# A change to a kernel

A Trainium2 kernel in raw Bass. Each change is traced through the code before it is run; then its result is given, and at the end why.

## The inputs

From the reference program:

~~~python
kernel_name = 'mk_seq_preln_d1_jaxref_r4_f7f46e'
_drawn_inputs = setup_inputs
def setup_inputs(seed: int=0):
    np.random.seed(seed)
    _w = jnp.asarray
    def _L0_attn_setup():
        import jax, jax.numpy as jnp
        import numpy as np
        B, S, D, N = (16, 512, 256, 16)
        key = jax.random.key(seed)
        ks = jax.random.split(key, 8)
        sc = lambda d: 1.0 / np.sqrt(d)
        return {'x': jax.random.normal(ks[0], (B, S, D), jnp.float32), 'WA': jax.random.normal(ks[1], (N, D), jnp.float32) * sc(D), 'WB': jax.random.normal(ks[2], (N, D), jnp.float32) * sc(D), 'WC': jax.random.normal(ks[3], (D, N), jnp.float32) * sc(N), 'WD': jax.random.normal(ks[4], (D, D), jnp.float32) * sc(D), 'bD': jax.random.normal(ks[5], (D,), jnp.float32) * 0.01, 'Wg': jax.random.normal(ks[6], (D, D), jnp.float32) * sc(D), 'bg': jax.random.normal(ks[7], (D,), jnp.float32) * 0.01}
    _L0_attn_in = _L0_attn_setup()
    def _L0_ffn_setup():
        import jax, jax.numpy as jnp
        import numpy as np
        B, S, H = (2, 512, 256)
        E, K, F_EXP, F_SHARED = (16, 2, 128, 256)
        key = jax.random.key(seed)
        ks = jax.random.split(key, 9)
        sc = 1.0 / np.sqrt(H)
        scf = 1.0 / np.sqrt(F_EXP)
        scfs = 1.0 / np.sqrt(F_SHARED)
        return {'x': jax.random.normal(ks[0], (B, S, H), dtype=jnp.float32), 'router_w': jax.random.normal(ks[1], (H, E), dtype=jnp.float32) * sc, 'gate_w': jax.random.normal(ks[2], (E, H, F_EXP), dtype=jnp.float32) * sc, 'up_w': jax.random.normal(ks[3], (E, H, F_EXP), dtype=jnp.float32) * sc, 'down_w': jax.random.normal(ks[4], (E, F_EXP, H), dtype=jnp.float32) * scf, 'shared_gate_w': jax.random.normal(ks[5], (H, F_SHARED), dtype=jnp.float32) * sc, 'shared_up_w': jax.random.normal(ks[6], (H, F_SHARED), dtype=jnp.float32) * sc, 'shared_down_w': jax.random.normal(ks[7], (F_SHARED, H), dtype=jnp.float32) * scfs}
    _L0_ffn_in = _L0_ffn_setup()
    _d = {'L0_attn_x': _L0_attn_in['x'], 'L0_attn_WA': _L0_attn_in['WA'], 'L0_attn_WB': _L0_attn_in['WB'], 'L0_attn_WC': _L0_attn_in['WC'], 'L0_attn_WD': _L0_attn_in['WD'], 'L0_attn_bD': _L0_attn_in['bD'], 'L0_attn_Wg': _L0_attn_in['Wg'], 'L0_attn_bg': _L0_attn_in['bg'], 'L0_ffn_router_w': _L0_ffn_in['router_w'], 'L0_ffn_gate_w': _L0_ffn_in['gate_w'], 'L0_ffn_up_w': _L0_ffn_in['up_w'], 'L0_ffn_down_w': _L0_ffn_in['down_w'], 'L0_ffn_shared_gate_w': _L0_ffn_in['shared_gate_w'], 'L0_ffn_shared_up_w': _L0_ffn_in['shared_up_w'], 'L0_ffn_shared_down_w': _L0_ffn_in['shared_down_w']}
    _x0 = _d['L0_attn_x']
    _d['L0_attn_x'] = jax.random.normal(jax.random.fold_in(jax.random.key(seed), 1), (16, 512, 256), dtype=_x0.dtype)
    del _x0
    return _d
def setup_inputs(seed=0):
    import zlib
    import numpy as np
    out = dict(_drawn_inputs(seed))
    spreads = {}
    factors = {'L0_attn_bD': 7.758, 'L0_attn_bg': 8.0}
    for name, (base, spread) in spreads.items():
        noise = np.random.default_rng([zlib.crc32(name.encode()), seed]).standard_normal(out[name].shape)
        drawn = base * np.exp(spread * noise) if base else spread * noise
        out[name] = jnp.asarray(drawn.astype(out[name].dtype))
    for name, factor in factors.items():
        out[name] = (out[name] * factor).astype(out[name].dtype)
    return out
~~~

## The kernel

This version passes the check below. Parts that the changes do not touch are left out, as marked.

~~~python
from contextlib import ExitStack
import concourse.bass as bass
from concourse import mybir
ALU = mybir.AluOpType
ACT = mybir.ActivationFunctionType
AX_X = mybir.AxisListType.X
F32 = mybir.dt.float32
F32R = mybir.dt.float32r
BF16 = mybir.dt.bfloat16
I32 = mybir.dt.int32
U32 = mybir.dt.uint32
P = 128
EPS = 1e-5
RSQRT_SEED = 1597463007.0
def preln_gated_scan_and_routed_experts(nc, x, wa_t, wb_t, wc_t, wgd_t, bias, router_w, gate_w, up_w, down_w,
                                        shared_gu, shared_down, out):
    B, S, D = x.shape
    N = wa_t.shape[1]
    E = router_w.shape[1]
    F = gate_w.shape[2]
    TOP = 2
    T = B * S
    KC = D // P
    J = S // P
    REGION = T + P
    ROWS = E // 2 * REGION
    HALF = 2 * (-(-(T // P + E - 1) // 8) * 4)
    PAIRS = HALF
    TILES = 2 * PAIRS
    GU = KC * 2 * F
    NOWHERE = 2 ** 30
    W = 16
    SLOTS = 4
    RING = 8
    META0, H2, META1, ROW = D, D + 4, 2 * D + 4, 2 * D + 8
    assert D == KC * P and F == P and D == 2 * F and E == B and E % 2 == 0 and GU == 2 * D and B == 16
    assert HALF <= P and HALF % 8 == 0 and SLOTS * J == 2 * RING
    best_rows = nc.dram_tensor("best_rows", (ROWS, META1), F32, kind="Internal").ap()
    second_rows = nc.dram_tensor("second_rows", (ROWS, ROW - H2), F32, kind="Internal").ap()
    sums = nc.dram_tensor("sums", (ROWS, D), F32, kind="Internal").ap()
    x_blocks = x.rearrange("b (j p) d -> p b j d", p=P)
    out_rows = out.rearrange("b s d -> (b s) d")
    with ExitStack() as ctx:
        def sb(name, shape, dt=F32):
            return ctx.enter_context(nc.sbuf_tensor(name, shape, dt))
        def psum(name, shape, dt=F32):
            return ctx.enter_context(nc.psum_tensor(name, shape, dt))
        def sem(name):
            return ctx.enter_context(nc.semaphore(name))
        ring = sb("ring", [P, SLOTS * J, ROW])
# ... lines 51 to 54 left out
        tile_no = sb("tile_no", [P, 1])
        ones = sb("ones", [P, P], BF16)
        chosen_sum = sb("chosen_sum", [P, J, TOP, E], BF16)
        slot0 = sb("slot0", [P, 2, J], I32)
        result_row = sb("result_row", [P, J], I32)
        starts = sb("starts", [1, TOP * P], I32)
        weights_at = sb("weights_at", [1, TILES], I32)
# ... lines 62 to 71 left out
        def sb_a(name, shape, dt=F32):
            return part_a.enter_context(nc.sbuf_tensor(name, shape, dt))
# ... lines 74 to 83 left out
        x_c = sb_a("x_c", [P, 2, D])
        gate_t = sb_a("gate_t", [P, 2, D])
# ... lines 86 to 94 left out
        raw2 = sb_a("raw2", [P, J, 6])
# ... lines 96 to 109 left out
        placed = sb_a("placed", [P, J, TOP, E])
        below = sb_a("below", [P, J, E + 1])
        under = sb_a("under", [P, J, E + 1])
        odds = sb_a("odds", [P, J, E + 1])
        odds_sum = sb_a("odds_sum", [P, J])
        part_a.close()
        late = raw_w[:].rearrange("q e w -> q (e w)")
        def staged(b, size, at=0):
            return late[:, b * 4 * D + at:b * 4 * D + at + size]
        bias_f, bias_rest = staged(0, 2 * D), staged(0, 2 * D, 2 * D)
# ... lines 120 to 134 left out
        target = sb("target", [P, RING, 2], I32)
# ... lines 136 to 138 left out
        gu = psum("gu", [P, 512])
        dn = psum("dn", [P, 512])
# ... lines 141 to 162 left out
        ln2_raw = sem("ln2_raw")
# ... lines 164 to 181 left out
        h2_ready = sem("h2_ready")
# ... lines 183 to 195 left out
        slots_ready = sem("slots_ready")
# ... lines 197 to 207 left out
        shared_added = sem("shared_added")
        id_ready = sem("id_ready")
        result_row_ready = sem("result_row_ready")
        sent0 = [sem(f"sent0{i}") for i in range(4)]
        sent1 = [sem(f"sent1{i}") for i in range(4)]
        count_done = sem("count_done")
        tab_step = sem("tab_step")
        tab_ready = sem("tab_ready")
        filled = sem("filled")
        sums_filled = sem("sums_filled")
        rows_in = [sem(f"rows_in{i}") for i in range(8)]
        sums_in = [sem(f"sums_in{i}") for i in range(8)]
        bt_done = sem("bt_done")
        bx_hi = sem("bx_hi")
        bx_lo = sem("bx_lo")
# ... lines 223 to 232 left out
        by_sent = [sem(f"by_sent{i}") for i in range(8)]
        NEWTON = 12
        EXPONENT = 2 ** 23
        PASSES = ((0, 0), (0, 1), (1, 0))
        gate_bank, up_bank, shared_out, c_bank = (dn, dn), (cb, gu), (dn, cb), (gu, cb)
        block = ctx.enter_context(nc.Block())
        def wait_apart(eng, semaphore, value):
            eng.wait_ge(semaphore, value)
            eng.nop(nofuse=True)
        def known(s, least):
            return not isinstance(s, int) or s >= least
# ... lines 244 to 251 left out
        def has_front(s):
            return not isinstance(s, int) or s + 1 < B
        def has_back(s):
            return not isinstance(s, int) or 0 <= s < B
        def gu_bank(p):
            return zv[p][:].rearrange("q (h w) -> q h w", h=2)
        @block.sync
        def _(sp):
            def load_x(b, m, n):
                if known(b, SLOTS):
                    wait_apart(sp, xc_ready, 2 * (b - SLOTS) + 2)
                sp.dma_start(xs[:, J * m:J * m + J, :], x_blocks[:, b, :, :]).then_inc(x_in[m], W)
            def load_expert(e):
                gate_up = raw_w[:, bass.ds(e, 1), :].rearrange("q e (c g f) -> q e c g f", c=KC, g=2)[:, 0]
                sp.dma_start(gate_up[:, :, 0, :], gate_w[e].rearrange("(c q) f -> q c f", q=P)).then_inc(raw_w_in, W)
                sp.dma_start(gate_up[:, :, 1, :], up_w[e].rearrange("(c q) f -> q c f", q=P)).then_inc(raw_w_in, W)
                sp.dma_start(raw_down[:, bass.ds(e, 1), :], down_w[e][:, None, :]).then_inc(raw_down_in, W)
            load_x(0, 0, 0)
            sp.dma_start(raw_wgd.rearrange("q (c n) -> q c n", c=KC), wgd_t.rearrange("(c q) n -> q c n", q=P)).then_inc(
# ... lines 271 to 286 left out
            load_x(3, 3, 0)
            def fill(rows, at, end, semaphore):
                regions = rows.rearrange("(g r) d -> r g d", r=REGION)
                nowhere = fill_rows[:, None, at:end].to_broadcast([P, E // 2, end - at])
                sp.dma_start(regions[0:P], nowhere).then_inc(semaphore, W)
                sp.dma_start(regions[REGION - P:REGION], nowhere).then_inc(semaphore, W)
# ... lines 293 to 295 left out
            wait_apart(sp, attn_lo, 4)
            wait_apart(sp, ffn_lo, 3)
            wait_apart(sp, bias_ready, 3)
            with sp.Fori(1, B // 4) as i:
                for m in range(4):
                    load_x(4 * i + m, m, i)
                    load_expert(4 * i + m - 4)
            for e in range(B - 4, B):
                load_expert(e)
            fill(sums, 0, D, sums_filled)
            wait_apart(sp, tab_ready, 2)
            for m in range(SLOTS):
                wait_apart(sp, sent0[m], W * J * B // SLOTS)
                if m < SLOTS - 1:
                    wait_apart(sp, sent1[m], W * J * B // SLOTS)
            regs = [sp.alloc_register(f"row_reg{m}") for m in range(8)]
            def starts_of(first):
                sp.load(regs, starts[0:1, bass.ds(first, 8)])
                return [sp.snap(r, min_val=0, max_val=ROWS - P) for r in regs]
            def load_best(q, r, at):
                for h in range(2):
                    sp.dma_start(ring[:, 2 * r + h, 0:META1], best_rows[bass.ds(at[h], P), :]).then_inc(rows_in[r], W)
            def load_second(q, r, at):
                for h in range(2):
                    sp.dma_start(ring[:, 2 * r + h, H2:ROW], second_rows[bass.ds(at[h], P), :]).then_inc(rows_in[r], W)
            def load_sums(q, r, at):
                for h in range(2):
                    sp.dma_start(ring[:, 2 * r + h, 0:D], sums[bass.ds(at[h], P), :]).then_inc(sums_in[r], W)
            for i in range(2):
                at = starts_of(8 * i)
                for m in range(4):
                    if 4 * i + m == RING - RING // SLOTS:
                        wait_apart(sp, sent1[SLOTS - 1], W * J * B // SLOTS)
                    load_best(4 * i + m, 4 * i + m, at[2 * m:2 * m + 2])
            with sp.Fori(1, HALF // 16) as i:
                for g in range(2):
                    at = starts_of(16 * i + 8 * g)
                    for m in range(4):
                        wait_apart(sp, by_sent[4 * g + m], 2 * W * i)
                        load_best(8 * i + 4 * g + m, 4 * g + m, at[2 * m:2 * m + 2])
            n = HALF // 16
            for g in range(2):
                at = starts_of(P + 8 * g)
                for m in range(4):
                    wait_apart(sp, by_sent[4 * g + m], 2 * W * n)
                    load_second(8 * n + 4 * g + m, 4 * g + m, at[2 * m:2 * m + 2])
            for g in range(2):
                at = starts_of(P + 8 * g)
                for m in range(4):
                    load_sums(8 * n + 4 * g + m, 4 * g + m, at[2 * m:2 * m + 2])
            with sp.Fori(n + 1, 2 * n) as i:
                for g in range(2):
                    at = starts_of(16 * i + 8 * g - 16 * n + P)
                    for m in range(4):
                        wait_apart(sp, by_sent[4 * g + m], 2 * W * i)
                        load_second(8 * i + 4 * g + m, 4 * g + m, at[2 * m:2 * m + 2])
                        load_sums(8 * i + 4 * g + m, 4 * g + m, at[2 * m:2 * m + 2])
            for r in range(RING):
                wait_apart(sp, by_sent[r], 2 * W * 2 * n)
        @block.tensor
        def _(pe):
            def transposes(bank, at, src, sem_, n=1):
                for k, s in enumerate(src):
                    last = pe.transpose(bank[:, at + P * k:at + P * k + P], s, ident[:])
                last.then_inc(sem_, n)
            def three_passes(dst, lhs, rhs, depth=KC):
                steps = [(a, b, c) for a, b in PASSES for c in range(depth)]
                for m, (a, b, c) in enumerate(steps):
                    last = pe.matmul(dst, lhs(a, c), rhs(b, c), start=m == 0, stop=m == len(steps) - 1)
                return last
            def shared_down_of(k, j):
                if j == 0:
                    pe.wait_ge(innerT_ready, 2 * k + 2)
                at = (j % 2) * D
                three_passes(shared_out[j // 2][:, at:at + D], lambda a, c: innerT[a][:, c, j * P:(j + 1) * P],
                             lambda b, c: wshd[b][:, c, :]).then_inc(dn_done, 1)
            def front_transposes(b, g):
                pe.wait_ge(xn_ready, J * b + 2 * g + 2)
                transposes(tr[g], 0, [xn[:, 2 * g + h, c * P:(c + 1) * P] for h in range(2) for c in range(KC)], t1_done)
# ... lines 375 to 380 left out
                def gates(g):
                    if g:
                        pe.wait_ge(gate_ready, 2 * f + 1)
                    elif known(f, 1):
                        pe.wait_ge(gate_ready, 2 * f)
                    projected(zv[0], 0, g).then_inc(z_done, 1)
                def less_dx(g):
                    if g:
                        pe.wait_ge(gated_ready, 2 * f + 1)
                    elif known(f, 1):
                        pe.wait_ge(gated_ready, 2 * f)
                    projected(zv[1], D, g)
# ... lines 393 to 445 left out
                def back_transposes(g):
                    pe.wait_ge(h2_ready, J * k + 2 * g + 2)
                    if not front:
                        pe.wait_ge(h2T_ready, 2 * k + g - 1)
                    transposes(tr[g], 0, [ring[:, J * m + 2 * g + h, H2 + c * P:H2 + (c + 1) * P]
                                          for h in range(2) for c in range(KC)], t2_done)
# ... lines 452 to 535 left out
            def rows_transposed(q, r, n):
                p = r % 2
                pe.wait_ge(rows_in[r], 2 * W * (n + 1))
                if known(q, 2):
                    pe.wait_ge(bx_lo, q - 1)
                transposes(btr[p], 0, [ring[:, 2 * r + h, H2 + c * P:H2 + (c + 1) * P]
                                       for h in range(2) for c in range(KC)], bt_done)
# ... lines 543 to 551 left out
            def inner_turned(q, p):
                pe.wait_ge(binner, q + 1)
                if known(q, 2):
                    pe.wait_ge(bh_ready, q - 1)
                transposes(bth[p], 0, [b_inner[:, p, h * F:(h + 1) * F] for h in range(2)], bth_done)
# ... lines 557 to 564 left out
            def eight_pairs(i, last=False):
                for g in range(2):
                    first = isinstance(i, int) and i == 0 and g == 0
                    behind = 0 if first else 4
                    use = regs[:8 + behind]
                    pe.load(use, weights_at[0:1, bass.ds(16 * i + 8 * g - behind, 8 + behind)])
                    at = [pe.snap(w, min_val=0, max_val=(E - 1) * D) for w in use]
                    for m in range(4):
                        r = 4 * g + m
                        q = 8 * i + r
                        here = behind + 2 * m
                        if not (last and r == 7):
                            rows_transposed(q + 1, (r + 1) % 8, i + (r == 7))
                        if known(q, 1):
                            inner_turned(q - 1, (m + 1) % 2)
                        if first and m == 0:
                            pe.wait_ge(w_lo_ready, E // 2)
                            pe.wait_ge(wd_lo_ready, E // 4)
                        gate_up(q, m % 2, at[here:here + 2])
                        if known(q, 2):
                            down(q - 2, m % 2, at[here - 4:here - 2])
                return at
# ... lines 587 to 596 left out
        def _(act):
            def normalise(dst, src, col, done):
                act.activation(dst, src, ACT.Identity, scale=rstd[:, col:col + 1],
                               bias=shift[:, col:col + 1]).then_inc(done, 1)
            def turned_out(dst, bank, g, done):
                act.activation(dst[:, :, g * 2 * P:(g + 1) * 2 * P].rearrange("q c (h t) -> q h c t", h=2),
                               bank[:].rearrange("q (h c t) -> q h c t", h=2, c=KC), ACT.Copy).then_inc(done, 1)
            def inner_hi(k, c):
                act.wait_ge(inner_ready, 2 * k + c + 1)
                if known(k, 1):
                    act.wait_ge(dn_done, J * k)
                act.activation(innerT[0][:, c, :], act_s[:, c, :], ACT.Copy).then_inc(innerT_hi, 1)
            def half(s, m, n):
# ... lines 610 to 621 left out
                def down_hi():
                    if isinstance(s, int) and B - 3 <= s < B - 1:
                        if s == B - 3:
                            act.wait_ge(raw_down_in, W * E)
                        for e in range((s - B + 3) * E // 2, (s - B + 4) * E // 2, 4):
                            act.activation(wd_hi[:, e:e + 4, :], raw_down[:, e:e + 4, :], ACT.Copy).then_inc(wd_hi_ready, 1)
                def gates_out(g):
                    act.wait_ge(z_done, 2 * f + g + 1)
                    if known(f, 1) or g:
                        act.wait_ge(x1_ready, 2 * f + g)
                    act.activation(gate_t[:], zv[0][:].rearrange("q (j d) -> q j d", j=2), ACT.Tanh,
                                   scale=0.5).then_inc(gate_ready, 1)
                def c_out(g):
                    act.wait_ge(c_done, 2 * f + g + 1)
                    if known(f, 1) or g:
                        act.wait_ge(x1_ready, 2 * f + g)
                    act.activation(x_c[:], c_bank[g][:].rearrange("q (j d) -> q j d", j=2), ACT.Copy).then_inc(c_ready, 1)
                def silu_out(c):
                    act.wait_ge(gate_done, 2 * k + c + 1)
                    if known(k, 1):
                        act.wait_ge(innerT_ready, 2 * k + c - 1)
                    act.activation(act_s[:, c, :], gate_bank[c][:], ACT.Silu).then_inc(silu_ready, 1)
                def h2(j):
                    row = ring[:, J * m + j, :]
                    normalise(row[:, H2:META1], row[:, 0:D], j, h2_ready)
                def states_out(q):
                    act.activation(state_parts[q:q + N, :], states[:], ACT.Copy).then_inc(states_hi, 1)
                def xn_of(j):
                    if xn_next:
                        normalise(xn[:, j, :], xs[:, J * ((m + 2) % 4) + j, :], J + j, xn_ready)
# ... lines 652 to 670 left out
                    states_out(64)
                if back:
                    act.wait_ge(newton, NEWTON * (s + 3))
                    for j in range(J):
                        h2(j)
                if xn_next:
                    act.wait_ge(newton, NEWTON * (s + 3))
# ... lines 678 to 734 left out
            def inner_turned_out(q, p):
                act.wait_ge(bth_done, q + 1)
                if known(q, 2):
                    act.wait_ge(bdn_done, q - 1)
                act.activation(b_innerT[0][:, p, :], (cb, misc)[p][:, 0:2 * F], ACT.Copy).then_inc(bh_hi, 1)
            def pair(q, p, last=False):
                if not last:
                    act.wait_ge(bt_done, q + 2)
                    if known(q, 1):
                        act.wait_ge(bgu_done, q)
                    act.activation(bx[0][:, 1 - p, :], tr[1 - p][:], ACT.Copy).then_inc(bx_hi, 1)
                if known(q, 1):
                    inner_turned_out(q - 1, 1 - p)
                act.wait_ge(bgu_done, q + 1)
                if known(q, 2):
                    act.wait_ge(binner, q - 1)
                act.activation(b_silu[:, p, :].rearrange("q (h f) -> q h f", h=2),
                               gu_bank(p)[:, :, 0:F], ACT.Silu).then_inc(bsilu, 1)
# ... lines 753 to 763 left out
        def _(dve):
# ... lines 765 to 770 left out
            def ln1_stats(b, m, n, j):
                if j == 0:
                    dve.wait_ge(x_in[m], W * (n + 1))
                if known(b, 1):
                    wait_apart(dve, ln1_moments, J * b - J + j + 1)
                dve.bn_stats(raw1[:, j, :], xs[:, J * m + j, :]).then_inc(ln1_raw, 1)
            def ln1_means(b, p, j):
                wait_apart(dve, ln1_raw, J * b + j + 1)
                dve.bn_aggr(moments[:, p, J + j, :], raw1[:, j, :]).then_inc(ln1_moments, 1)
# ... lines 780 to 833 left out
            def turned_rest(dst, bank, g):
                at = slice(g * 2 * P, (g + 1) * 2 * P)
                return dve.tensor_tensor(dst[1][:, :, at].rearrange("q c (h t) -> q h c t", h=2),
                                         bank[:].rearrange("q (h c t) -> q h c t", h=2, c=KC),
                                         dst[0][:, :, at].rearrange("q c (h t) -> q h c t", h=2).bitcast(F32), ALU.subtract)
            def half(s, m, n):
# ... lines 840 to 846 left out
                def y_gated(g):
                    dve.wait_ge(c_done, 2 * f + g + 1)
                    dve.wait_ge(gate_ready, 2 * f + g + 1)
                    dve.scalar_tensor_tensor(gate_t[:], gate_t[:], -1.0, zv[1][:].rearrange("q (j d) -> q j d", j=2),
                                             ALU.add, ALU.mult).then_inc(gated_ready, 1)
                def y_sum(g):
                    dve.wait_ge(gated_ready, 2 * f + g + 1)
                    dve.wait_ge(xc_ready, 2 * f + g + 1)
                    if g == 0 and known(f, SLOTS):
                        dve.wait_ge(sent0[mf], W * J * nf)
                        dve.wait_ge(sent1[mf], W * J * nf)
                    at = J * mf + 2 * g
                    dve.scalar_tensor_tensor(ring[:, at:at + 2, 0:D], gate_t[:], 0.5, x_c[:],
                                             ALU.mult, ALU.add).then_inc(x1_ready, 1)
                def y_stats(j):
                    dve.wait_ge(x1_ready, 2 * f + j // 2 + 1)
                    if known(f, 1):
                        wait_apart(dve, ln2_moments, J * f - J + j + 1)
                    dve.bn_stats(raw2[:, j, :], ring[:, J * mf + j, 0:D]).then_inc(ln2_raw, 1)
                def y_means(j):
                    wait_apart(dve, ln2_raw, J * f + j + 1)
                    dve.bn_aggr(moments[:, 1 - p, j, :], raw2[:, j, :]).then_inc(ln2_moments, 1)
                def gated_inner(b, c):
                    dve.wait_ge(silu_ready, 2 * b + c + 1)
                    dve.wait_ge(up_done, 2 * b + c + 1)
                    dve.tensor_tensor(act_s[:, c, :], up_bank[c][:], act_s[:, c, :], ALU.mult).then_inc(inner_ready, 1)
                def add_shared(g):
                    dve.wait_ge(dn_done, J * (k - 1) + 2 * g + 2)
                    two = ring[:, J * mt + 2 * g:J * mt + 2 * g + 2, 0:D]
                    dve.tensor_tensor(two, two, shared_out[g][:].rearrange("q (j d) -> q j d", j=2),
                                      ALU.add).then_inc(shared_added, 1)
                def stats(j):
                    if stats_next:
                        ln1_stats(s + 3, (m + 3) % 4, n + (m >= 1), j)
                def means(j):
                    if stats_next:
                        ln1_means(s + 3, 1 - p, j)
                def places(b):
                    dve.wait_ge(rank_done, b + 1)
                    dve.tensor_tensor(place[:], misc[:, 0:J * TOP * E].rearrange("q (j k e) -> q j k e", j=J, k=TOP),
                                      direction[:], ALU.mult).then_inc(rank_out, 1)
                def places_from_base(b):
                    dve.wait_ge(rank_out, b + 1)
                    dve.tensor_tensor(place[:], place[:], first_place[:], ALU.add).then_inc(place_ready, 1)
                def count(b):
                    dve.tensor_tensor(chosen_sum[:], chosen_sum[:], chosen[:], ALU.add).then_inc(sum_ready, 1)
                def places_chosen(b):
                    dve.wait_ge(place_ready, b + 1)
                    dve.tensor_tensor(placed[:], chosen[:], place[:], ALU.mult).then_inc(placed_ready, 1)
                def slots(b, r):
                    dve.wait_ge(placed_ready, b + 1)
                    if known(b, 2):
                        dve.wait_ge(sent0[(r + 2) % 4], W * J * ((b - 2) // 4 + 1) if isinstance(b, int)
                                    else W * J * (n + (r == 2)))
                    with nc.allow_low_precision(reason="one integer below 2 ** 24 and zeros"):
                        dve.tensor_reduce(slot0[:, r % 2, :], placed[:, :, 0, :], AX_X, ALU.add).then_inc(slots_ready, 1)
                        dve.tensor_reduce(ring[:, J * r:J * r + J, META0].bitcast(I32), placed[:, :, 1, :], AX_X,
                                          ALU.add).then_inc(slots_ready, 1)
                def odds_reciprocal(b):
                    dve.wait_ge(prob_step, 5 * b + 1)
                    dve.reciprocal(odds[:], odds[:]).then_inc(prob_step, 1)
                def odds_of(b):
                    dve.wait_ge(prob_step, 5 * b + 2)
                    dve.scalar_tensor_tensor(odds[:], under[:], 1.0, odds[:], ALU.add, ALU.mult).then_inc(prob_step, 1)
                def odds_total(b):
                    dve.wait_ge(prob_step, 5 * b + 3)
                    dve.tensor_reduce(odds_sum[:], odds[:, :, 0:E], AX_X, ALU.add).then_inc(prob_step, 1)
                def best_weight(b, r):
                    dve.wait_ge(prob_step, 5 * b + 4)
                    dve.reciprocal(ring[:, J * r:J * r + J, META0 + 1], odds_sum[:]).then_inc(prob_step, 1)
                def next_newton(i):
                    if front:
                        newton_op(s + 3, 1 - p, i)
# ... lines 920 to 926 left out
                def down_lo():
                    if isinstance(s, int) and B - 3 <= s < B - 1:
                        for e in range((s - B + 3) * E // 2, (s - B + 4) * E // 2, 4):
                            dve.wait_ge(wd_hi_ready, e // 4 + 1)
                            dve.tensor_tensor(wd_lo[:, e:e + 4, :], raw_down[:, e:e + 4, :], wd_hi[:, e:e + 4, :].bitcast(F32),
                                              ALU.subtract).then_inc(wd_lo_ready, 1)
# ... lines 933 to 1075 left out
            def first_stats(b):
                for j in range(J):
                    ln1_stats(b, b, 0, j)
                for j in range(J):
                    ln1_means(b, b, j)
# ... lines 1081 to 1088 left out
            def bias_link(ins):
                nonlocal bias_ops
                bias_ops += 1
                ins.then_inc(bias_step, 1)
                dve.wait_ge(bias_step, bias_ops)
# ... lines 1094 to 1125 left out
            def rows_rest(p):
                dve.tensor_tensor(bx[1][:, p, :], tr[p][:], bx[0][:, p, :].bitcast(F32), ALU.subtract).then_inc(bx_lo, 1)
            def inner_rest(q, p):
                dve.wait_ge(bh_hi, q + 1)
                dve.tensor_tensor(b_innerT[1][:, p, :], (cb, misc)[p][:, 0:2 * F], b_innerT[0][:, p, :].bitcast(F32),
                                  ALU.subtract).then_inc(bh_ready, 1)
            def results_out(q, r, n, second):
                dve.wait_ge(bdn_done, q + 1)
                if known(n, 1):
                    dve.wait_ge(by_sent[r], 2 * W * n)
                if second:
                    dve.wait_ge(sums_in[r], 2 * W * (n - HALF // 16 + 1))
                at = (META1 if second else META0) + 1
                for h in range(2):
                    row = ring[:, 2 * r + h, :]
                    ins = dve.scalar_tensor_tensor(y[:, r, h, :], (gu, dn)[r % 2][:, h * D:(h + 1) * D], row[:, at:at + 1],
                                                   row[:, 0:D], ALU.mult, ALU.add)
                ins.then_inc(by_ready, 1)
            def pair(q, r, n, second, last=False):
                p = r % 2
                if not last:
                    dve.wait_ge(bx_hi, q + 2)
                    rows_rest(1 - p)
                if known(q, 1):
                    inner_rest(q - 1, 1 - p)
                dve.wait_ge(bsilu, q + 1)
                if known(q, 2):
                    dve.wait_ge(bth_done, q - 1)
                dve.tensor_tensor(b_inner[:, p, :].rearrange("q (h f) -> q h f", h=2), gu_bank(p)[:, :, F:2 * F],
                                  b_silu[:, p, :].rearrange("q (h f) -> q h f", h=2), ALU.mult).then_inc(binner, 1)
                if known(q, 2):
                    results_out(q - 2, (r + 6) % 8, n if r >= 2 else n - 1, second)
# ... lines 1158 to 1183 left out
        def _(pool):
            steps = 0
            def link(ins):
                nonlocal steps
                steps += 1
                ins.then_inc(const_step, 1)
                wait_apart(pool, const_step, steps)
# ... lines 1191 to 1226 left out
            def half(s, m, n):
# ... lines 1228 to 1231 left out
                def x_plus_c(g):
                    wait_apart(pool, c_ready, 2 * f + g + 1)
                    pool.tensor_tensor(x_c[:], xs[:, J * mf + 2 * g:J * mf + 2 * g + 2, :], x_c[:],
                                       ALU.add).then_inc(xc_ready, 1)
                def inner_lo(b, c):
                    wait_apart(pool, innerT_hi, 2 * b + c + 1)
                    pool.tensor_tensor(innerT[1][:, c, :], act_s[:, c, :], innerT[0][:, c, :].bitcast(F32),
                                       ALU.subtract).then_inc(innerT_ready, 1)
                def send_second(j):
                    pool.indirect_dma_start(
                        out=second_rows, out_offset=bass.IndirectOffsetOnAxis(
                            ap=ring[:, J * mt + j, META0:META0 + 1].bitcast(I32), axis=0),
                        in_=ring[:, J * mt + j, H2:ROW], in_offset=None).then_inc(sent1[mt], W)
                def send_best(j):
                    pool.indirect_dma_start(
                        out=best_rows, out_offset=bass.IndirectOffsetOnAxis(ap=slot0[:, mt % 2, j:j + 1], axis=0),
                        in_=ring[:, J * mt + j, 0:META1], in_offset=None).then_inc(sent0[mt], W)
                def second_weight(b, r):
                    wait_apart(pool, prob_step, 5 * b + 5)
                    pool.tensor_tensor(ring[:, J * r:J * r + J, META1 + 1], odds[:, :, E],
                                       ring[:, J * r:J * r + J, META0 + 1], ALU.mult).then_inc(probs_ready, 1)
                if tail:
                    inner_lo(k - 1, 1)
                    second_weight(k - 1, mt)
                if front:
                    x_plus_c(0)
                if tail:
                    wait_apart(pool, slots_ready, 2 * k)
                    wait_apart(pool, probs_ready, k)
                    wait_apart(pool, id_ready, k)
                    wait_apart(pool, h2_ready, J * k)
                    if isinstance(s, int) and s == 1:
                        wait_apart(pool, filled, 4 * W)
                    for j in range(2 if last else J):
                        send_second(j)
                if front:
                    x_plus_c(1)
                if tail:
                    wait_apart(pool, shared_added, 2 * k - 1)
                    send_best(0)
                    send_best(1)
                    wait_apart(pool, shared_added, 2 * k)
                    send_best(2)
                    send_best(3)
                if last:
                    send_second(2)
                    send_second(3)
                if back:
                    if known(k, SLOTS):
                        wait_apart(pool, sent1[m], W * J * n)
                    if known(k, 1):
                        wait_apart(pool, result_row_ready, k)
                    pool.tensor_copy(ring[:, J * m:J * m + J, META1].bitcast(I32), result_row[:]).then_inc(id_ready, 1)
                    wait_apart(pool, id_ready, k + 1)
                    pool.tensor_scalar(result_row[:], result_row[:], S, None, ALU.add).then_inc(result_row_ready, 1)
                    wait_apart(pool, under_ready, k + 1)
                    if known(k, 1):
                        wait_apart(pool, probs_ready, k)
                    pool.tensor_scalar(odds[:], under[:], -1.0, 1.0, ALU.mult, ALU.add).then_inc(prob_step, 1)
                    inner_lo(k, 0)
            half_steps(pool, half)
            def targets(q, r, n, at, second):
                wait_apart(pool, rows_in[r], 2 * W * (n + 1))
                if known(n, 1):
                    wait_apart(pool, by_sent[r], 2 * W * n)
                pool.tensor_tensor(target[:, r, :], ring[:, 2 * r:2 * r + 2, META1 if second else META0].bitcast(I32),
                                   repeats[:, int(second), bass.ds(at, 2)], ALU.add).then_inc(target_ready, 1)
            def send_pair(q, r, second):
                wait_apart(pool, target_ready, q + 1)
                wait_apart(pool, by_ready, q + 1)
                rows, size = (out_rows, T) if second else (sums, ROWS)
                for h in range(2):
                    pool.indirect_dma_start(
                        out=rows, out_offset=bass.IndirectOffsetOnAxis(ap=target[:, r, h:h + 1], axis=0),
                        in_=y[:, r, h, :], in_offset=None, bounds_check=size - 1,
                        oob_is_err=False).then_inc(by_sent[r], W)
            wait_apart(pool, repeat_step, 3)
            def eight_pairs(i, first, second):
                for r in range(8):
                    for ahead in range(r + (r > 0), min(r + 2, 8)):
                        targets(8 * i + ahead, ahead, i, 16 * (i - first) + 2 * ahead, second)
                    send_pair(8 * i + r, r, second)
            wait_apart(pool, sums_filled, 2 * W)
            eight_pairs(0, 0, False)
            with pool.Fori(1, HALF // 16) as i:
                eight_pairs(i, 0, False)
            with pool.Fori(HALF // 16, HALF // 8) as i:
                eight_pairs(i, HALF // 16, True)
def kernel(**inputs):
    import numpy as _np
    import concourse.bacc as _bacc
    from concourse import mybir as _mybir
    from concourse.bass_utils import run_bass_kernel_spmd as _run
    a = {k: _np.asarray(v) for k, v in inputs.items()}
    laid = {
        "x": a["L0_attn_x"],
        "wa_t": a["L0_attn_WA"].T,
        "wb_t": a["L0_attn_WB"].T,
        "wc_t": a["L0_attn_WC"].T,
        "wgd_t": _np.concatenate([a["L0_attn_Wg"].T, a["L0_attn_WD"].T], axis=1),
        "bias": _np.concatenate([a["L0_attn_bg"], a["L0_attn_bD"]])[None],
        "router_w": a["L0_ffn_router_w"],
        "gate_w": a["L0_ffn_gate_w"],
        "up_w": a["L0_ffn_up_w"],
        "down_w": a["L0_ffn_down_w"],
        "shared_gu": _np.concatenate([a["L0_ffn_shared_gate_w"], a["L0_ffn_shared_up_w"]], axis=1),
        "shared_down": a["L0_ffn_shared_down_w"],
    }
    nc = _bacc.Bacc("TRN2", target_bir_lowering=False, num_devices=1)
    arrays, args = {}, []
    for name, v in laid.items():
        v = _np.ascontiguousarray(v)
        arrays[f"in_{name}"] = v
        args.append(nc.dram_tensor(f"in_{name}", v.shape, _mybir.dt.from_np(v.dtype), kind="ExternalInput").ap())
    args.append(nc.dram_tensor("out_0", laid["x"].shape, _mybir.dt.float32, kind="ExternalOutput").ap())
    preln_gated_scan_and_routed_experts(nc, *args)
    r = _run(nc, [arrays], core_ids=[0])
    return r.results[0]["out_0"]
~~~

## The check

Each version is built for the chip and then run in the instruction-level simulator with its race detector on. The run must end, and the outputs must be finite and agree with the reference within bounds. A version can fail by a data race, a semaphore race, a deadlock, NaN or inf, wrong values, a read of memory that it has not written, or a refusal by the build. The simulator fills memory that was never written with NaN and refuses most reads of bytes that still belong to an earlier tile.

## Change 1, to the kernel above

~~~diff
--- before.py
+++ after.py
@@ -32,13 +32,13 @@
     W = 16
     SLOTS = 4
     RING = 8
-    META0, H2, META1, ROW = D, D + 4, 2 * D + 4, 2 * D + 8
+    META0, H2, META1, ROW = 0, 4, D + 4, D + 8
     assert D == KC * P and F == P and D == 2 * F and E == B and E % 2 == 0 and GU == 2 * D and B == 16
     assert HALF <= P and HALF % 8 == 0 and SLOTS * J == 2 * RING
     best_rows = nc.dram_tensor("best_rows", (ROWS, META1), F32, kind="Internal").ap()
     second_rows = nc.dram_tensor("second_rows", (ROWS, ROW - H2), F32, kind="Internal").ap()
-    sums = nc.dram_tensor("sums", (ROWS, D), F32, kind="Internal").ap()
     x_blocks = x.rearrange("b (j p) d -> p b j d", p=P)
+    out_blocks = out.rearrange("b (j p) d -> p b j d", p=P)
     out_rows = out.rearrange("b s d -> (b s) d")
     with ExitStack() as ctx:
         def sb(name, shape, dt=F32):
@@ -55,7 +55,7 @@
         tile_no = sb("tile_no", [P, 1])
         ones = sb("ones", [P, P], BF16)
         chosen_sum = sb("chosen_sum", [P, J, TOP, E], BF16)
-        slot0 = sb("slot0", [P, 2, J], I32)
+        slot = sb("slot", [P, 2, TOP, J], I32)
         result_row = sb("result_row", [P, J], I32)
         starts = sb("starts", [1, TOP * P], I32)
         weights_at = sb("weights_at", [1, TILES], I32)
@@ -112,6 +112,7 @@
         under = sb_a("under", [P, J, E + 1])
         odds = sb_a("odds", [P, J, E + 1])
         odds_sum = sb_a("odds_sum", [P, J])
+        sums = sb_a("sums", [P, SLOTS * J, D])
         part_a.close()
         late = raw_w[:].rearrange("q e w -> q (e w)")
         def staged(b, size, at=0):
@@ -214,9 +215,8 @@
         tab_step = sem("tab_step")
         tab_ready = sem("tab_ready")
         filled = sem("filled")
-        sums_filled = sem("sums_filled")
+        stored = [sem(f"stored{i}") for i in range(4)]
         rows_in = [sem(f"rows_in{i}") for i in range(8)]
-        sums_in = [sem(f"sums_in{i}") for i in range(8)]
         bt_done = sem("bt_done")
         bx_hi = sem("bx_hi")
         bx_lo = sem("bx_lo")
@@ -261,6 +261,9 @@
                 if known(b, SLOTS):
                     wait_apart(sp, xc_ready, 2 * (b - SLOTS) + 2)
                 sp.dma_start(xs[:, J * m:J * m + J, :], x_blocks[:, b, :, :]).then_inc(x_in[m], W)
+            def store(b, m):
+                wait_apart(sp, shared_added, 2 * b + 2)
+                sp.dma_start(out_blocks[:, b, :, :], sums[:, J * m:J * m + J, :]).then_inc(stored[m], W)
             def load_expert(e):
                 gate_up = raw_w[:, bass.ds(e, 1), :].rearrange("q e (c g f) -> q e c g f", c=KC, g=2)[:, 0]
                 sp.dma_start(gate_up[:, :, 0, :], gate_w[e].rearrange("(c q) f -> q c f", q=P)).then_inc(raw_w_in, W)
@@ -296,13 +299,20 @@
             wait_apart(sp, attn_lo, 4)
             wait_apart(sp, ffn_lo, 3)
             wait_apart(sp, bias_ready, 3)
-            with sp.Fori(1, B // 4) as i:
+            for b in range(4, 8):
+                if b >= 6:
+                    store(b - 6, b - 6)
+                load_x(b, b - 4, 1)
+                load_expert(b - 4)
+            with sp.Fori(2, B // 4) as i:
                 for m in range(4):
+                    store(4 * i + m - 6, (m + 2) % 4)
                     load_x(4 * i + m, m, i)
                     load_expert(4 * i + m - 4)
             for e in range(B - 4, B):
+                store(e - 2, (e + 2) % 4)
                 load_expert(e)
-            fill(sums, 0, D, sums_filled)
+            store(B - 2, (B - 2) % 4)
             wait_apart(sp, tab_ready, 2)
             for m in range(SLOTS):
                 wait_apart(sp, sent0[m], W * J * B // SLOTS)
@@ -318,10 +328,9 @@
             def load_second(q, r, at):
                 for h in range(2):
                     sp.dma_start(ring[:, 2 * r + h, H2:ROW], second_rows[bass.ds(at[h], P), :]).then_inc(rows_in[r], W)
-            def load_sums(q, r, at):
-                for h in range(2):
-                    sp.dma_start(ring[:, 2 * r + h, 0:D], sums[bass.ds(at[h], P), :]).then_inc(sums_in[r], W)
             for i in range(2):
+                if i == 1:
+                    store(B - 1, (B - 1) % 4)
                 at = starts_of(8 * i)
                 for m in range(4):
                     if 4 * i + m == RING - RING // SLOTS:
@@ -334,22 +343,12 @@
                         wait_apart(sp, by_sent[4 * g + m], 2 * W * i)
                         load_best(8 * i + 4 * g + m, 4 * g + m, at[2 * m:2 * m + 2])
             n = HALF // 16
-            for g in range(2):
-                at = starts_of(P + 8 * g)
-                for m in range(4):
-                    wait_apart(sp, by_sent[4 * g + m], 2 * W * n)
-                    load_second(8 * n + 4 * g + m, 4 * g + m, at[2 * m:2 * m + 2])
-            for g in range(2):
-                at = starts_of(P + 8 * g)
-                for m in range(4):
-                    load_sums(8 * n + 4 * g + m, 4 * g + m, at[2 * m:2 * m + 2])
-            with sp.Fori(n + 1, 2 * n) as i:
+            with sp.Fori(n, 2 * n) as i:
                 for g in range(2):
                     at = starts_of(16 * i + 8 * g - 16 * n + P)
                     for m in range(4):
                         wait_apart(sp, by_sent[4 * g + m], 2 * W * i)
                         load_second(8 * i + 4 * g + m, 4 * g + m, at[2 * m:2 * m + 2])
-                        load_sums(8 * i + 4 * g + m, 4 * g + m, at[2 * m:2 * m + 2])
             for r in range(RING):
                 wait_apart(sp, by_sent[r], 2 * W * 2 * n)
         @block.tensor
@@ -642,8 +641,7 @@
                         act.wait_ge(innerT_ready, 2 * k + c - 1)
                     act.activation(act_s[:, c, :], gate_bank[c][:], ACT.Silu).then_inc(silu_ready, 1)
                 def h2(j):
-                    row = ring[:, J * m + j, :]
-                    normalise(row[:, H2:META1], row[:, 0:D], j, h2_ready)
+                    normalise(ring[:, J * m + j, H2:META1], sums[:, J * m + j, :], j, h2_ready)
                 def states_out(q):
                     act.activation(state_parts[q:q + N, :], states[:], ACT.Copy).then_inc(states_hi, 1)
                 def xn_of(j):
@@ -671,6 +669,9 @@
                     states_out(64)
                 if back:
                     act.wait_ge(newton, NEWTON * (s + 3))
+                    if known(k, SLOTS):
+                        act.wait_ge(sent0[m], W * J * n)
+                        act.wait_ge(sent1[m], W * J * n)
                     for j in range(J):
                         h2(j)
                 if xn_next:
@@ -853,16 +854,15 @@
                     dve.wait_ge(gated_ready, 2 * f + g + 1)
                     dve.wait_ge(xc_ready, 2 * f + g + 1)
                     if g == 0 and known(f, SLOTS):
-                        dve.wait_ge(sent0[mf], W * J * nf)
-                        dve.wait_ge(sent1[mf], W * J * nf)
+                        dve.wait_ge(stored[mf], W * nf)
                     at = J * mf + 2 * g
-                    dve.scalar_tensor_tensor(ring[:, at:at + 2, 0:D], gate_t[:], 0.5, x_c[:],
+                    dve.scalar_tensor_tensor(sums[:, at:at + 2, :], gate_t[:], 0.5, x_c[:],
                                              ALU.mult, ALU.add).then_inc(x1_ready, 1)
                 def y_stats(j):
                     dve.wait_ge(x1_ready, 2 * f + j // 2 + 1)
                     if known(f, 1):
                         wait_apart(dve, ln2_moments, J * f - J + j + 1)
-                    dve.bn_stats(raw2[:, j, :], ring[:, J * mf + j, 0:D]).then_inc(ln2_raw, 1)
+                    dve.bn_stats(raw2[:, j, :], sums[:, J * mf + j, :]).then_inc(ln2_raw, 1)
                 def y_means(j):
                     wait_apart(dve, ln2_raw, J * f + j + 1)
                     dve.bn_aggr(moments[:, 1 - p, j, :], raw2[:, j, :]).then_inc(ln2_moments, 1)
@@ -872,7 +872,7 @@
                     dve.tensor_tensor(act_s[:, c, :], up_bank[c][:], act_s[:, c, :], ALU.mult).then_inc(inner_ready, 1)
                 def add_shared(g):
                     dve.wait_ge(dn_done, J * (k - 1) + 2 * g + 2)
-                    two = ring[:, J * mt + 2 * g:J * mt + 2 * g + 2, 0:D]
+                    two = sums[:, J * mt + 2 * g:J * mt + 2 * g + 2, :]
                     dve.tensor_tensor(two, two, shared_out[g][:].rearrange("q (j d) -> q j d", j=2),
                                       ALU.add).then_inc(shared_added, 1)
                 def stats(j):
@@ -896,11 +896,11 @@
                 def slots(b, r):
                     dve.wait_ge(placed_ready, b + 1)
                     if known(b, 2):
-                        dve.wait_ge(sent0[(r + 2) % 4], W * J * ((b - 2) // 4 + 1) if isinstance(b, int)
-                                    else W * J * (n + (r == 2)))
+                        for sent in (sent0, sent1):
+                            dve.wait_ge(sent[(r + 2) % 4], W * J * ((b - 2) // 4 + 1) if isinstance(b, int)
+                                        else W * J * (n + (r == 2)))
                     with nc.allow_low_precision(reason="one integer below 2 ** 24 and zeros"):
-                        dve.tensor_reduce(slot0[:, r % 2, :], placed[:, :, 0, :], AX_X, ALU.add).then_inc(slots_ready, 1)
-                        dve.tensor_reduce(ring[:, J * r:J * r + J, META0].bitcast(I32), placed[:, :, 1, :], AX_X,
+                        dve.tensor_reduce(slot[:, r % 2].rearrange("q k j -> q j k"), placed[:], AX_X,
                                           ALU.add).then_inc(slots_ready, 1)
                 def odds_reciprocal(b):
                     dve.wait_ge(prob_step, 5 * b + 1)
@@ -1133,13 +1133,10 @@
                 dve.wait_ge(bdn_done, q + 1)
                 if known(n, 1):
                     dve.wait_ge(by_sent[r], 2 * W * n)
-                if second:
-                    dve.wait_ge(sums_in[r], 2 * W * (n - HALF // 16 + 1))
                 at = (META1 if second else META0) + 1
                 for h in range(2):
-                    row = ring[:, 2 * r + h, :]
-                    ins = dve.scalar_tensor_tensor(y[:, r, h, :], (gu, dn)[r % 2][:, h * D:(h + 1) * D], row[:, at:at + 1],
-                                                   row[:, 0:D], ALU.mult, ALU.add)
+                    ins = dve.tensor_scalar(y[:, r, h, :], (gu, dn)[r % 2][:, h * D:(h + 1) * D],
+                                            ring[:, 2 * r + h, at:at + 1], None, ALU.mult)
                 ins.then_inc(by_ready, 1)
             def pair(q, r, n, second, last=False):
                 p = r % 2
@@ -1239,12 +1236,11 @@
                                        ALU.subtract).then_inc(innerT_ready, 1)
                 def send_second(j):
                     pool.indirect_dma_start(
-                        out=second_rows, out_offset=bass.IndirectOffsetOnAxis(
-                            ap=ring[:, J * mt + j, META0:META0 + 1].bitcast(I32), axis=0),
+                        out=second_rows, out_offset=bass.IndirectOffsetOnAxis(ap=slot[:, mt % 2, 1, j:j + 1], axis=0),
                         in_=ring[:, J * mt + j, H2:ROW], in_offset=None).then_inc(sent1[mt], W)
                 def send_best(j):
                     pool.indirect_dma_start(
-                        out=best_rows, out_offset=bass.IndirectOffsetOnAxis(ap=slot0[:, mt % 2, j:j + 1], axis=0),
+                        out=best_rows, out_offset=bass.IndirectOffsetOnAxis(ap=slot[:, mt % 2, 0, j:j + 1], axis=0),
                         in_=ring[:, J * mt + j, 0:META1], in_offset=None).then_inc(sent0[mt], W)
                 def second_weight(b, r):
                     wait_apart(pool, prob_step, 5 * b + 5)
@@ -1256,32 +1252,27 @@
                 if front:
                     x_plus_c(0)
                 if tail:
-                    wait_apart(pool, slots_ready, 2 * k)
+                    wait_apart(pool, slots_ready, k)
                     wait_apart(pool, probs_ready, k)
                     wait_apart(pool, id_ready, k)
                     wait_apart(pool, h2_ready, J * k)
                     if isinstance(s, int) and s == 1:
                         wait_apart(pool, filled, 4 * W)
-                    for j in range(2 if last else J):
-                        send_second(j)
+                    for j in range(J):
+                        send_best(j)
                 if front:
                     x_plus_c(1)
                 if tail:
-                    wait_apart(pool, shared_added, 2 * k - 1)
-                    send_best(0)
-                    send_best(1)
-                    wait_apart(pool, shared_added, 2 * k)
-                    send_best(2)
-                    send_best(3)
-                if last:
-                    send_second(2)
-                    send_second(3)
+                    for j in range(J):
+                        send_second(j)
                 if back:
                     if known(k, SLOTS):
+                        wait_apart(pool, sent0[m], W * J * n)
                         wait_apart(pool, sent1[m], W * J * n)
                     if known(k, 1):
                         wait_apart(pool, result_row_ready, k)
-                    pool.tensor_copy(ring[:, J * m:J * m + J, META1].bitcast(I32), result_row[:]).then_inc(id_ready, 1)
+                    pool.tensor_copy(ring[:, J * m:J * m + J, META0:META1 + 1:META1 - META0].bitcast(I32),
+                                     result_row[:, :, None].to_broadcast([P, J, TOP])).then_inc(id_ready, 1)
                     wait_apart(pool, id_ready, k + 1)
                     pool.tensor_scalar(result_row[:], result_row[:], S, None, ALU.add).then_inc(result_row_ready, 1)
                     wait_apart(pool, under_ready, k + 1)
@@ -1296,25 +1287,27 @@
                     wait_apart(pool, by_sent[r], 2 * W * n)
                 pool.tensor_tensor(target[:, r, :], ring[:, 2 * r:2 * r + 2, META1 if second else META0].bitcast(I32),
                                    repeats[:, int(second), bass.ds(at, 2)], ALU.add).then_inc(target_ready, 1)
-            def send_pair(q, r, second):
+            def send_pair(q, r):
                 wait_apart(pool, target_ready, q + 1)
                 wait_apart(pool, by_ready, q + 1)
-                rows, size = (out_rows, T) if second else (sums, ROWS)
                 for h in range(2):
                     pool.indirect_dma_start(
-                        out=rows, out_offset=bass.IndirectOffsetOnAxis(ap=target[:, r, h:h + 1], axis=0),
-                        in_=y[:, r, h, :], in_offset=None, bounds_check=size - 1,
+                        out=out_rows, out_offset=bass.IndirectOffsetOnAxis(ap=target[:, r, h:h + 1], axis=0),
+                        in_=y[:, r, h, :], in_offset=None, compute_op=ALU.add, bounds_check=T - 1,
                         oob_is_err=False).then_inc(by_sent[r], W)
             wait_apart(pool, repeat_step, 3)
             def eight_pairs(i, first, second):
                 for r in range(8):
                     for ahead in range(r + (r > 0), min(r + 2, 8)):
                         targets(8 * i + ahead, ahead, i, 16 * (i - first) + 2 * ahead, second)
-                    send_pair(8 * i + r, r, second)
-            wait_apart(pool, sums_filled, 2 * W)
+                    send_pair(8 * i + r, r)
+            for m in range(SLOTS):
+                wait_apart(pool, stored[m], W * B // SLOTS)
             eight_pairs(0, 0, False)
             with pool.Fori(1, HALF // 16) as i:
                 eight_pairs(i, 0, False)
+            for r in range(RING):
+                wait_apart(pool, by_sent[r], 2 * W * HALF // 16)
             with pool.Fori(HALF // 16, HALF // 8) as i:
                 eight_pairs(i, HALF // 16, True)
 def kernel(**inputs):
~~~

### Trace

1. Hunks in order.
- Constants: META0, H2, META1, ROW become 0, 4, 260, 264. DRAM `sums` goes and `out_blocks` arrives.
- `slot0` [P,2,J] becomes `slot` [P,2,TOP,J]. `sums` [P,16,256] joins part A.
- `sums_filled` and `sums_in` go; four `stored` semaphores arrive.
- Sync: `store` is added, the load loop is partly unrolled, the sums fill and loads go, and `store(B - 1)` sits between the first two groups of `load_best`.
- Scalar: `h2` reads `sums`, writes `ring`, and gains waits on `sent0[m]` and `sent1[m]`.
- Vector: `y_sum`, `y_stats` and `add_shared` use `sums`. `slots` is one reduction. `results_out` only scales.
- Pool: sends are reordered without `shared_added`. The id goes to META0 and META1. Both phases accumulate into `out_rows`, with waits before and between them.

2. Space. `ring` loses 16*256*4 = 16384 bytes per partition and `sums` adds 16384. `slot` adds 32 bytes. Peak use in part A grows by about 32 bytes; the total cannot be formed.

3. Row layout. A best row is columns 0:260: id at 0, weight at 1, h2 at 4:260. A second row is 4:264: h2, id at 260, weight at 261. Both widths are 260, matching `META1` and `ROW - H2`. `load_best` and `load_second` put them back at the same columns. The initialisation of pad columns and `fill_rows` lies in left-out lines; both layouts carry the same four metadata columns at each name.

4. Sync order. Stores 0 and 1 go out at b = 6, 7. The loop has i = 2, 3, so 4i+m-6 covers 2..9. Then e = 12..15 stores 10..13, followed by 14 and 15. Each block is stored once, and (m+2)%4 equals (4i+m-6)%4.

5. Can store(b-6) hold back a needed load_x(b)? It waits for `shared_added` 2(b-6)+2, produced in half b-5. That half computes first-layer statistics for at most b-2, already loaded. Batch b is needed only in half b-3. At b = 6, half 1 needs batch 4, which is loaded. No cycle.

6. `y_sum` for f = 4 waits `stored[0]` >= 16, one store, batch 0. For f = 15 it waits `stored[3]` >= 48: batches 3, 7, 11. Store 11 needs half 12, while `y_sum(15)` is in half 14. The next store on the same semaphore needs `y_sum` of that batch, so two stores of one `stored[m]` are never in flight together. Partial DMA counts cannot mix.

7. Lifetime of `sums`. `h2` reads after `newton`, which follows the second-layer means. `add_shared` waits `dn_done`, which follows the PE work on all the h2 transposes. The store waits for both shared adds, and reuse waits for the store. DMA completion, not queue order, carries the last edge.

8. Does anything now overwrite `ring` during a send? `h2` waits `sent0[m]` and `sent1[m]` at 64*n; four sends of 16 per batch give 64. Pool waits for the same pair before its id copy. `best_weight` has no direct wait, but `prob_step` 5b+1 comes from Pool's odds instruction after those waits, and `best_weight` waits 5b+4. That chain covers column 1 too.

9. Slot buffers. `slots(b)` waits for both sends of b-2. For b = 4 in half 5, r = 0 and the count is 64 on block 2, whose first batch is 2. For b = 6, r = 2 and n+1 = 2 gives 128 on block 0, covering batch 4. The reduction of [P,J,TOP,E] yields [P,J,TOP], the shape of the rearranged `slot`. It increments `slots_ready` once per batch, matching `slots_ready, k`. No printed waiter keeps the factor 2.

10. Sends need id, weights and h2. Pool waits `slots_ready` k, `probs_ready` k, `id_ready` k and `h2_ready` 4k before the first `send_best`. The second weight follows the best weight by `prob_step` 5b+5. The id copy addresses columns 0 and 260, [P,J,2], as does the broadcast source.

11. The removed `shared_added` waits had also ordered PE reads of `ring` before reloads. Is that lost? `load_best` 0..3 writes blocks 0 and 1 (batches 12, 13), after `store(14)` waited `shared_added` 30, hence after their transposes. `load_best` 4..7 follows `store(15)` and its wait for 32. Pair 6 also waits `sent1[3]`. The edge is replaced.

12. Part A storage is reused. Pool's `target` once inherited PE completion through Pool's `shared_added` waits. Pool now waits every `stored[m]` at 64 before `eight_pairs`; store 15 implies `shared_added` 32 and `dn_done` complete. `bx` is written after `bt_done`, behind earlier PE work.

13. Can later tensors overlap `sums` while store 15 reads it? `sums` is the last part-A allocation. Later tensors visible by use include b_silu 2 KiB, b_inner 2 and y 16. Part A includes x_c and gate_t and apparently much more, but left-out declarations prevent a proof. No printed line shows an overlap.

14. Accumulation. Every block of `out` is stored before the first add, since `stored[m]` reaches 16*16/4 = 64. HALF is 80, so the best phase has i = 0..4: two sends of 16 per ring slot per trip give 160. The new wait is 2*16*80//16 = 160, exactly all of them. The Trainium skill's DMA page warns that an accumulate may lose another access's write to the same bytes; this wait separates best and second of one token.

15. Within a phase each token has one best and one second row. Does an overlapping tile repeat a row, once harmless and now added twice? `target` adds `repeats[:, int(second), ...]`, a value per partition and tile, and out-of-range targets are dropped by `bounds_check=T - 1`. Its computation is left out. Its shape allows row-wise masking, and the former plain scatters also left repeated rows unordered unless masked. That supports disjoint rows without proving them. The Pool queue is software DGE, which the same page requires for DMA accumulation.

16. Bounds and result. Best targets are now token ids below 8192, bounded by T-1; filler ids use NOWHERE. The result is x1 + shared + w1*y1 + w2*y2. `tensor_scalar` has one PSUM tensor and a [P,1] SBUF scalar, a legal form. DVE reads weights after the rows have passed through PE and Scalar.

17. Second phase loads run i = 5..9; `starts_of(16 * i + 8 * g - 16 * n + P)` begins at 128. Each waits `by_sent` at 32*i, so all users of the old row are finished. The removed sums loads leave no printed waiter.

18. Forecast: a pass. The riskiest access is the accumulating scatter; `wait_apart(pool, stored[m], W * B // SLOTS)` and the by_sent wait at 160 close its printed hazards. Residual risk is a repeated row, then a part-A overlap; neither follows from printed code.

Verdict before the run: it passes the check (chance of passing: 72 in 100).

### Result

The version deadlocked.

~~~text
DeadlockException: Deadlock detected!
simulate(): machine quiescent with 41 timeline(s) still parked — deadlock:
  core 0 I-2750: parked on SemWait { wait: SyncWait { sync_type: semaphore, id: 164, ant_name: Some("silu_ready"), wait_mode: sem_ge_imm, wait_value: Some(27), wait_reg: None }, receive_overhead_ns: 29 }
  core 0 I-338: parked on SemWait { wait: SyncWait { sync_type: semaphore, id: 169, ant_name: Some("shared_added"), wait_mode: sem_ge_imm, wait_value: Some(28), wait_reg: None }, receive_overhead_ns: 0 }
  core 0 I-5777: parked on SemWait { wait: SyncWait { sync_type: semaphore, id: 117, ant_name: Some("raw_down_in"), wait_mode: sem_ge_imm, wait_value: Some(256), wait_reg: None }, receive_overhead_ns: 8 }
~~~

## Trying a fix

The cut message prints 3 of 41 parked timelines. `shared_added` >= 28 belongs to `store(13, ...)`, since 2*13+2 = 28. `raw_down_in` >= 256 is W*E in `down_hi`, reached when s == B - 3 = 13. `silu_ready` >= 27 is batch 13's first half of the shared expert, whose activation is unfinished. The changed last loop puts `store(13)` before `load_expert(15)`, so only 15 loads, 240, can arrive. But `add_shared` adds batch k - 1, so batch 13's sums come in half 14, behind Scalar's wait in half 13. Each waits for the other. Step 5 examined only `load_x`. A repair can issue every expert load before a store that needs half 14. Issuing the last four ahead of stores 10 to 14 restores their unguarded order and also mends `store(12)` before `load_expert(14)`. Earlier loads were passed.

~~~diff
--- before.py
+++ after.py
@@ -311,7 +311,7 @@
                     load_expert(4 * i + m - 4)
             for e in range(B - 4, B):
-                store(e - 2, (e + 2) % 4)
                 load_expert(e)
-            store(B - 2, (B - 2) % 4)
+            for b in range(B - 6, B - 1):
+                store(b, b % 4)
             wait_apart(sp, tab_ready, 2)
             for m in range(SLOTS):
~~~

After `load_x(15)` the last four expert loads need no wait, so `raw_down_in` reaches 256 before Scalar needs it. Stores 10 to 14 keep their order and semaphores; `y_sum(14)` and `y_sum(15)` need stores 10 and 11, from halves 11 and 12. No space or count changes. The deadlock may still hide a fault in the routed phases: a repeated row in the accumulating scatter, or storage laid over part A while store 15 reads `sums`. Those keep the chance moderate. Chance of passing: 73 in 100.

The patched version passed the check.

The run confirms that the deadlock is gone, and the check found no fault behind it; the patched version was not run on a chip. The patch cures the fault and gives up only the place of stores 10 to 13 ahead of the last expert loads. "also mends `store(12)`" is wrong: Sync had passed that store when it parked at 28. The halves rest on the left-out definition of `k`, read as `s` from `has_back` and `has_front`. The order of `down_hi` and `silu_out` within half 13 is left out too; the wait parked at `silu_ready` >= 27 fits it.

## Why change 1 failed

The deciding rule comes from the code: a blocking wait holds every later instruction of its queue. Before the change the last loop held `load_expert(e)` alone, so no wait stood between `load_x(15)` and the last four expert loads. A chip would hang as well, since the semaphores can never be met; the Trainium skill's page on debugging hangs names unsatisfiable semaphore waits as a usual cause.

The trace in hindsight. Step 5 stopped short. It asked "Can store(b-6) hold back a needed load_x(b)?", tested b = 6 and wrote "No cycle." Only the x loads were tested. Step 4 had listed "e = 12..15 stores 10..13" and treated the order as bookkeeping; the expert loads behind those stores were never followed to their consumer.

`act.wait_ge(raw_down_in, W * E)` under `if s == B - 3` is printed. So are the one `raw_down_in` increment in `load_expert` and the wait in `store`. Step 5's own rule, that batch b is added in half b+1, was enough to compare the two sides before the run.

Step 18 therefore forecast a pass wrongly and named the wrong riskiest access. The doubts in steps 13 and 15 concern lines that also stand in the patched version, whose check showed neither an overlap nor a doubled row.

To carry over. When a wait is inserted ahead of loads on an in-order queue, follow every load behind it, not only the nearest kind, to its consumer, and compare the pipeline step that consumes it with the step that satisfies the new wait. Run the last trips with numbers, especially where a consumer waits for the full count of a semaphore.
